# A change to a kernel

A Trainium2 kernel in Tile for eight cores. Each change is traced through the code before it is run; then its result is given, and at the end why.

## The inputs

From the reference program:

~~~python
kernel_name = 'mk_decoder_postln_d1_seqx_r4_52bafe'
~~~

The reference program's inputs, by name, type and shape, before any split over the cores:

~~~text
x: bfloat16 [2, 1024, 256]
ctx_1024: bfloat16 [2, 64, 256]
L0_attn_W_in: bfloat16 [256, 64]
L0_attn_b_in: bfloat16 [64]
L0_attn_W_gate: bfloat16 [256, 256]
L0_attn_b_gate: bfloat16 [256]
L0_attn_W_out: bfloat16 [256, 256]
L0_attn_b_out: bfloat16 [256]
L0_attn_A: bfloat16 [64, 64]
L0_attn_Bm: bfloat16 [64, 64]
L0_attn_C: bfloat16 [256, 64]
L0_attn_D: bfloat16 [256, 64]
L0_xattn_Wq: bfloat16 [256, 256]
L0_xattn_bq: bfloat16 [256]
L0_xattn_Wk: bfloat16 [256, 256]
L0_xattn_bk: bfloat16 [256]
L0_xattn_Wv: bfloat16 [256, 256]
L0_xattn_bv: bfloat16 [256]
L0_xattn_Wo: bfloat16 [256, 256]
L0_xattn_bo: bfloat16 [256]
L0_ffn_Wr: bfloat16 [256, 8]
L0_ffn_br: bfloat16 [8]
L0_ffn_W_up: bfloat16 [4, 256, 682]
L0_ffn_b_up: bfloat16 [4, 682]
L0_ffn_W_down: bfloat16 [8, 682, 256]
L0_ffn_b_down: bfloat16 [8, 256]
~~~

## The kernel

This version passes the check below.

~~~python
import numpy as np
import ml_dtypes
import concourse.bass as bass
from concourse import mybir
A = mybir.AluOpType
ACTF = mybir.ActivationFunctionType
AX = mybir.AxisListType
ET = mybir.EngineType
dt = mybir.dt
F32 = dt.float32
BF = dt.bfloat16
GROUPS = [list(range(8))]
EPS = 1e-5
F = 682
CAP = 256.0
ROUNDS = 6
def input_shard_spec():
    return {
        "x": ("core_a", ("core_b", "hbm"), None),
        "ctx_1024": ("core_a", None, None),
    }
def _tables():
    ident = np.eye(128, dtype=np.float32)
    ones = np.ones((128, 128), np.float32)
    mask = np.zeros((128, 8), np.float32)
    for p in range(128):
        mask[p, p // 16] = 0.25
    selc = np.zeros((128, 16), np.float32)
    for p in range(128):
        selc[p, p % 16] = 1.0
    small = np.concatenate([ident, ones, mask, selc], 1)
    sel = np.zeros((16, 1024), np.float32)
    for b in range(8):
        for m in range(128):
            sel[2 * b + m // 64, b * 128 + m] = -1.0
    pm = np.zeros((8, 64, 24), np.float32)
    for c in range(8):
        for d in range(3):
            j = c - 1 - d
            if j >= 0 and j // 4 == c // 4:
                pm[c, :, d * 8 + j] = 1.0
    f = np.zeros((ROUNDS, 16))
    df = np.zeros((ROUNDS, 16))
    i = np.arange(16)
    f[0] = 2.0 ** (-64 + 4 * (i + 1))
    f[1] = 2.0 ** (4 * (i + 1) / 17.0)
    w = 2.0 ** (4 / 17.0) - 1
    for r in range(2, ROUNDS):
        f[r] = 1 + w * (i + 1) / 17.0
        w = w / 17.0 * (1 + 2.0 ** -16)
    for r in range(ROUNDS):
        df[r] = f[r] - np.concatenate([[2.0 ** -64 if r == 0 else 1.0], f[r][:-1]])
    add = np.concatenate([np.tile((f[2:] - 1).T, (8, 1)), np.tile(df[2:].reshape(1, -1), (128, 1))], 1)
    tf = np.concatenate([np.tile(f.T, (8, 1)), np.tile(df.reshape(1, -1), (128, 1)), add], 1)
    bf = ml_dtypes.bfloat16
    return small.astype(bf), sel.astype(bf), pm.astype(bf), tf.astype(np.float32)
def kernel(tc, ins, outs):
    nc = tc.nc
    out = outs[0]
    small_np, sel_np, pm_np, f32_np = _tables()
    small_d = nc.inline_tensor(small_np, name="tab_small")
    sel_d = nc.inline_tensor(sel_np, name="tab_sel")
    pm_d = nc.inline_tensor(pm_np, name="tab_pm")
    f32_d = nc.inline_tensor(f32_np, name="tab_f32")
    V, S, G, T = nc.vector, nc.scalar, nc.gpsimd, nc.tensor
    NTF = f32_np.shape[1]
    with tc.sbuf_pool(name="sbuf", bufs=1) as sb, tc.psum_pool(name="ps", bufs=7) as pp, tc.psum_pool(name="pd", bufs=1) as pd:
        def t_(shape, dtype, name):
            return sb.tile(shape, dtype, name=name)
        def ps(shape, dtype=F32):
            return pp.tile(shape, dtype, name="bank", tag="bank")
        def mm(o, lhsT, rhs, start, stop):
            T.matmul(o, lhsT=lhsT, rhs=rhs, start=start, stop=stop, skip_group_check=True)
        def flat(ap):
            return ap.rearrange("p a b -> p (a b)")
        x_sb = t_([128, 2, 256], BF, "x_sb")
        tab = t_([128, 280], BF, "tab")
        win = t_([128, 2, 64], BF, "win")
        ch1 = t_([64, 128], BF, "ch1")
        bm = t_([128, 64], BF, "bm")
        cd = t_([128, 2, 128], BF, "cd")
        wg = t_([128, 2, 256], BF, "wg")
        wo1 = t_([128, 2, 256], BF, "wo1")
        ctx = t_([64, 256], BF, "ctx")
        wq = t_([128, 2, 256], BF, "wq")
        wk = t_([128, 2, 256], BF, "wk")
        wv = t_([128, 2, 256], BF, "wv")
        wo2 = t_([128, 2, 256], BF, "wo2")
        wr = t_([128, 2, 8], BF, "wr")
        wup = t_([128, 4, 2, F], BF, "wup")
        wdn = t_([128, 4, 5, 2, 256], BF, "wdn")
        wdl = t_([128, 8, 256], BF, "wdl")
        wupl = t_([128, 2, 2, 128], BF, "wupl")
        brow = t_([26, 128], BF, "brow")
        bul = t_([2, 128], BF, "bul")
        brw = t_([128, 5, 256], BF, "brw")
        pm = t_([64, 3, 8], BF, "pm")
        zz = t_([128, 512], BF, "zz")
        V.memset(zz[:], 0.0)
        V.memset(brw[:, 3], 0.0)
        sel = t_([128, 1024], BF, "sel")
        G.memset(sel[:], 0.0)
        tf = t_([128, NTF], F32, "tf")
        def kt(a):
            return a[:, :].rearrange("(k p) f -> p k f", p=128)
        def row(a):
            return a[:].unsqueeze(0)
        ld = nc.sync.dma_start
        ld(out=ch1[:, 0:64], in_=ins["L0_attn_A"][:, :])
        ld(out=tab[:], in_=small_d[:, :])
        ld(out=x_sb[:], in_=ins["x"][0].rearrange("(t p) h -> p t h", p=128))
        ld(out=bm[64:128, :], in_=ins["L0_attn_Bm"][:, :])
        ld(out=win[:], in_=kt(ins["L0_attn_W_in"]))
        ld(out=brw[0:1, 3, 0:64], in_=row(ins["L0_attn_b_in"]))
        ld(out=cd[:, :, 0:64], in_=kt(ins["L0_attn_C"]))
        ld(out=cd[:, :, 64:128], in_=kt(ins["L0_attn_D"]))
        ld(out=wg[:], in_=kt(ins["L0_attn_W_gate"]))
        pid = nc.sync.partition_id()
        ld(out=pm[:], in_=pm_d[bass.ds(pid, 1), :, :].rearrange("o p f -> (o p) f"))
        ld(out=ctx[:], in_=ins["ctx_1024"][0])
        ld(out=wk[:], in_=kt(ins["L0_xattn_Wk"]))
        ld(out=wv[:], in_=kt(ins["L0_xattn_Wv"]))
        ld(out=wo1[:], in_=kt(ins["L0_attn_W_out"]))
        V.memset(bul[:], 0.0)
        V.memset(brw[:, 0:3], 0.0)
        V.memset(brw[:, 4], 0.0)
        gd = nc.gpsimd.dma_start
        gd(out=brow[0:2, :], in_=ins["L0_attn_b_gate"][:].rearrange("(k p) -> k p", p=128))
        gd(out=brow[2:4, :], in_=ins["L0_xattn_bq"][:].rearrange("(k p) -> k p", p=128))
        gd(out=brow[4:6, :], in_=ins["L0_xattn_bk"][:].rearrange("(k p) -> k p", p=128))
        gd(out=brow[6:26, :], in_=ins["L0_ffn_b_up"][:, 0:640].rearrange("g (k p) -> g k p", p=128))
        for h in range(2):
            gd(out=bul[:, 64 * h:64 * h + 42], in_=ins["L0_ffn_b_up"][:, 640:F].rearrange("(q h) f -> h q f", h=2)[h])
        gd(out=brw[0:1, 0, :], in_=row(ins["L0_attn_b_out"]))
        gd(out=brw[0:1, 1, :], in_=row(ins["L0_xattn_bv"]))
        gd(out=brw[0:1, 2, :], in_=row(ins["L0_xattn_bo"]))
        ld(out=wq[:], in_=kt(ins["L0_xattn_Wq"]))
        ld(out=sel[0:16], in_=sel_d[:, :])
        ld(out=wo2[:], in_=kt(ins["L0_xattn_Wo"]))
        ld(out=brw[0:1, 4, 0:8], in_=row(ins["L0_ffn_br"]))
        ld(out=wr[:], in_=kt(ins["L0_ffn_Wr"]))
        ld(out=tf[:], in_=f32_d[:, :])
        ident = tab[:, 0:128]
        ones = tab[:, 128:256]
        hmask = tab[:, 256:264]
        selc = tab[:, 264:280]
        i64 = tab[0:64, 0:64]
        i64h = tab[64:128, 64:128]
        e_send = t_([64, 16], BF, "e_send")
        e_recv = t_([64, 8, 16], BF, "e_recv")
        p_send = t_([128, 256], F32, "p_send")
        p_recv = t_([128, 256], F32, "p_recv")
        th_send = t_([128, 8], F32, "th_send")
        th_recv = t_([128, 8, 8], F32, "th_recv")
        o_send = t_([128, 2, 256], BF, "o_send")
        o_recv = [t_([128, 8, 256], BF, f"o_recv{i}") for i in range(2)]
        neghalf = t_([128, 1], F32, "neghalf")
        V.memset(neghalf[:], -0.5)
        epst = t_([128, 1], F32, "epst")
        V.memset(epst[:], EPS)
        vbd = t_([128, 8, 34], BF, "vbd")
        V.memset(e_send[:], 0.0)
        V.memset(vbd[:], 0.0)
        V.memset(vbd[0:64, :, 16:17], 1.0)
        V.memset(vbd[64:128, :, 33:34], 1.0)
        mid = [t_([128, 5, 256], BF, f"mid{g}") for g in range(4)]
        midl = [t_([128, 256], BF, f"midl{g}") for g in range(2)]
        V.memset(th_send[:], 0.0)
        mxt = [t_([128, 128], BF, f"mx{t}") for t in range(2)]
        for t in range(2):
            G.memset(mxt[t][:], 0.0)
        with tc.collective(replica_groups=GROUPS,
                           shared_outs=[e_recv[:], p_recv[:], th_recv[:], o_recv[0][:], o_recv[1][:]], sems=5) as cc:
            s_e, s_p, s_t, s_o0, s_o1 = cc.sems
            s_o = [s_o0, s_o1]
            def aux():
                return pd.tile([128, 512], F32, name="dm", tag="dm")
            dm_ps = aux()
            def warm(n):
                mm(dm_ps[:, 0:n], zz[:, 0:128], zz[:, 0:n], True, True)
            man = tc.manual_schedule(engines={ET.PE, ET.Activation, ET.DVE, ET.Pool, ET.SP})
            man.__enter__()
            identf = t_([128, 128], F32, "identf")
            pw = t_([64, 4, 64], BF, "pw")
            tri = t_([64, 2, 64], BF, "tri")
            tru = {4: tri[:, 0], 16: tri[:, 1], 64: pw[:, 3]}
            aa = {1: ch1[:, 0:64], 64: pw[:, 1], 128: pw[:, 2]}
            att = {1: ch1[:, 64:128]}
            for n in (2, 4, 8, 16, 32, 256):
                aa[n] = t_([64, 64], BF, f"a{n}")[:]
            for n in (2, 4, 8, 16, 32, 64, 128, 256, 512):
                att[n] = t_([64, 64], BF, f"at{n}")[:]
            def chain(n):
                p0 = ps([64, 64])
                mm(p0[:], att[n], aa[n], True, True)
                V.tensor_copy(aa[2 * n], p0[:])
                p1 = ps([64, 64])
                mm(p1[:], aa[n], att[n], True, True)
                S.activation(att[2 * n], p1[:], ACTF.Copy)
            def triple(n):
                p_ = ps([64, 64])
                mm(p_[:], att[n], aa[2 * n], True, True)
                V.tensor_copy(tru[n], p_[:])
            G.tensor_copy(pw[:, 0], i64)
            G.tensor_copy(identf[:], ident)
            G.memset(wdl[:], 0.0)
            G.memset(wupl[:], 0.0)
            for g in range(2):
                G.memset(midl[g][:], 1.0)
            dumb = t_([128, 1], F32, "dumb")
            S.activation(dumb[:], neghalf[:], ACTF.Tanh)
            ta_ps = ps([64, 64], BF)
            T.transpose(ta_ps[:], aa[1], i64)
            V.tensor_copy(att[1], ta_ps[:])
            xT = t_([128, 2, 256], BF, "xT")
            def x_t(k):
                xt_ps = ps([128, 256], BF)
                for t in range(2):
                    T.transpose(xt_ps[:, t * 128:(t + 1) * 128], x_sb[:, t, k * 128:(k + 1) * 128], ident)
                if k == 0:
                    V.tensor_copy(xT[:, k], xt_ps[:])
                else:
                    S.activation(xT[:, k], xt_ps[:], ACTF.Copy)
            tb_ps = ps([64, 64], BF)
            T.transpose(tb_ps[:], bm[64:128, :], i64h)
            gt = t_([64, 5, 64], BF, "gt")
            S.activation(gt[:, 0], tb_ps[:], ACTF.Copy)
            chain(1)
            x_t(0)
            x_t(1)
            ba = t_([128, 4, 64], BF, "ba")
            b0_ps = ps([128, 64])
            mm(b0_ps[64:128], gt[:, 0], aa[1], True, True)
            S.activation(ba[64:128, 1], b0_ps[64:128], ACTF.Copy)
            b1_ps = ps([64, 64])
            mm(b1_ps[:], aa[1], gt[:, 0], True, True)
            V.tensor_copy(gt[:, 1], b1_ps[:])
            ut = t_([128, 256], BF, "ut")
            u_ps = [ps([128, 128]), ps([128, 128])]
            for h in range(2):
                hs = slice(h * 128, (h + 1) * 128)
                mm(u_ps[h][64:128, :], win[:, 0], xT[:, 0, hs], True, False)
                mm(u_ps[h][64:128, :], win[:, 1], xT[:, 1, hs], False, False)
                mm(u_ps[h][64:128, :], brw[:, 3, 0:64], ones, False, True)
            chain(2)
            V.tensor_copy(ut[64:128, 0:128], u_ps[0][64:128, :])
            S.activation(ut[64:128, 128:256], u_ps[1][64:128, :], ACTF.Copy)
            b2_ps = ps([128, 2, 64])
            mm(b2_ps[64:128, 0], gt[:, 0], aa[2], True, False)
            mm(b2_ps[64:128, 1], gt[:, 1], aa[2], False, True)
            V.tensor_copy(ba[64:128, 2:4], b2_ps[64:128])
            u4 = ut[64:128, :].rearrange("p (c i) -> p c i", i=4)
            def blocks(p_, src, ws, dst):
                for i in (3, 2, 1, 0):
                    mm(p_[:], ws[i], src[:, :, i], i == 3, i == 0)
                V.tensor_copy(dst, p_[:])
            cdT = t_([128, 256], BF, "cdT")
            cd_ps = ps([128, 256], BF)
            for d in range(2):
                T.transpose(cd_ps[:, d * 128:(d + 1) * 128], cd[:, d], ident)
            chain(4)
            S.activation(cdT[:], cd_ps[:], ACTF.Copy, scale=0.5)
            e1 = t_([64, 64], BF, "e1")
            blocks(ps([64, 64]), u4, [ba[64:128, 3], ba[64:128, 2], ba[64:128, 1], bm[64:128, :]], e1[:])
            e1v = e1[:].rearrange("p (c i) -> p c i", i=4)
            chain(8)
            triple(4)
            g_ps = ps([64, 3, 64])
            mm(g_ps[:, 0], aa[2], gt[:, 0], True, False)
            mm(g_ps[:, 1], aa[2], gt[:, 1], False, False)
            mm(g_ps[:, 2], aa[1], att[2], False, True)
            bcol = t_([128, 28], F32, "bcol")
            b_ps = ps([128, 32], BF)
            T.transpose(b_ps[:, 0:26], brow[:], ident[0:26, 0:26])
            T.transpose(b_ps[:, 26:28], bul[:], ident[0:2, 0:2])
            V.tensor_copy(bcol[:], b_ps[:, 0:28])
            bg2 = t_([128, 2], F32, "bg2")
            V.tensor_scalar(bg2[:], bcol[:, 0:2], 0.5, None, A.mult)
            chain(16)
            e2 = t_([64, 16], BF, "e2")
            blocks(ps([64, 16]), e1v, [tru[4], aa[8], aa[4], i64], e2[:])
            e2v = e2[:].rearrange("p (c i) -> p c i", i=4)
            triple(16)
            chain(32)
            V.tensor_copy(gt[:, 2:5], g_ps[:])
            h_ps = ps([64, 128])
            h3_ps, h2_ps, h1_ps = h_ps[:, 0:4], h_ps[:, 16:32], h_ps[:, 64:128]
            def local(p_, ev, w1, w2, start):
                pv = p_.rearrange("p (b j) -> p b j", j=4)
                mm(pv[:, :, 1:4], i64, ev[:, :, 0:3], start, False)
                mm(pv[:, :, 2:4], w1, ev[:, :, 0:2], False, False)
                mm(pv[:, :, 3:4], w2, ev[:, :, 0:1], False, False)
            local(h1_ps, e1v, aa[4], aa[8], True)
            blocks(ps([64, 4]), e2v, [tru[16], aa[32], aa[16], i64], e_send[:, 0:4])
            cc.remote_dma_broadcast_einops(e_recv[:], e_send[:], remote_sem=s_e, repeat="R p f -> S p R f")
            local(h2_ps, e2v, aa[16], aa[32], False)
            bc = t_([128, 4, 256], BF, "bc")
            bcp = {}
            def bcs(k):
                bcp[k] = p_ = ps([128, 256])
                mm(p_[0:64], [att[1], att[2], gt[:, 4], att[4]][k], cdT[0:64], True, True)
                mm(p_[64:128], gt[:, k], cdT[0:64], True, True)
            def bce(k):
                p_ = bcp[k]
                if k % 2:
                    S.activation(bc[:, k], p_[:], ACTF.Copy)
                elif k:
                    V.tensor_copy(bc[:, k], p_[:])
                else:
                    V.tensor_tensor(bc[64:128, k], p_[64:128], cdT[64:128], A.add)
                    S.activation(bc[0:64, k], p_[0:64], ACTF.Copy)
            chain(64)
            bcs(0)
            cx_ps = ps([128, 2, 64], BF)
            for k in range(2):
                T.transpose(cx_ps[:, k], ctx[:, k * 128:(k + 1) * 128], i64)
            ctxT = t_([128, 2, 2, 64], BF, "ctxT")
            S.activation(ctxT[:], cx_ps[:].unsqueeze(2).to_broadcast([128, 2, 2, 64]), ACTF.Copy)
            chain(128)
            triple(64)
            bcs(1)
            bce(0)
            bcs(2)
            p5 = ps([64, 64])
            mm(p5[:], aa[256], att[256], True, True)
            S.activation(att[512], p5[:], ACTF.Copy)
            bce(1)
            bce(2)
            bcs(3)
            bce(3)
            tg = t_([128, 2, 256], BF, "tg")
            gp = {}
            def gate_mm(d, ks=range(2)):
                if 0 in ks:
                    gp[d] = ps([128, 256])
                for k in ks:
                    mm(gp[d][:], wg[:, k, d * 128:(d + 1) * 128], xT[:, k], k == 0, k == 1)
            def gate_act(d):
                S.activation(tg[:, d], gp[d][:], ACTF.Tanh, bias=bg2[:, d:d + 1], scale=0.5)
            e3 = e_send
            mm(h3_ps[:, 1:4], i64, e3[:, 0:3], False, False)
            mm(h3_ps[:, 2:4], aa[64], e3[:, 0:2], False, False)
            mm(h3_ps[:, 3:4], aa[128], e3[:, 0:1], False, False)
            w3 = [t_([64, 4, 64], BF, f"w3_{d}") for d in range(2)]
            kbd = t_([128, 2, 8, 64], BF, "kbd")
            kT = t_([128, 2, 64], BF, "kT")
            kp = []
            def ctx_k():
                for d in range(2):
                    k_ps = ps([128, 64])
                    for k in range(2):
                        mm(k_ps[:], wk[:, k, d * 128:(d + 1) * 128], ctxT[:, k, 0], k == 0, k == 1)
                    kp.append(k_ps)
            def mk_kbd(d):
                    G.tensor_tensor(kbd[:, d], kT[:, d].unsqueeze(1).to_broadcast([128, 8, 64]),
                                    hmask.unsqueeze(2).to_broadcast([128, 8, 64]), A.mult)
            def wcarry(d, n):
                p_ = ps([64, 256])
                mm(p_[:], att[n], flat(pw[:]), True, True)
                if d == 0:
                    V.tensor_copy(flat(w3[d][:]), p_[:])
                else:
                    S.activation(flat(w3[d][:]), p_[:], ACTF.Copy)
            wcarry(0, 256)
            ctx_k()
            def ctx_v():
                vv_ps = ps([128, 256])
                for k in range(2):
                    mm(vv_ps[:], ctxT[:, k].rearrange("p a b -> p (a b)"), wv[:, k], k == 0, False)
                mm(vv_ps[:], ones, brw[:, 1], False, True)
                vv3 = vv_ps[:].rearrange("p (b c) -> p b c", c=32)
                def evac():
                    S.activation(vbd[0:64, :, 0:16], vv3[0:64, :, 0:16], ACTF.Copy)
                    S.activation(vbd[64:128, :, 17:33], vv3[64:128, :, 16:32], ACTF.Copy)
                return evac
            y_ps = [ps([128, 256]) for d in range(2)]
            yv = [y_ps[d][:].rearrange("p (c i) -> p c i", i=4) for d in range(2)]
            def y_local(d, ks=range(4)):
                ds = slice(d * 128, (d + 1) * 128)
                if 0 in ks:
                    mm(y_ps[d][:], bc[64:128, 0, ds], ut[64:128, :], True, False)
                for k in [k for k in ks if k]:
                    mm(yv[d][:, :, k:4], bc[64:128, k, ds], u4[:, :, 0:4 - k], False, False)
            cc.wait_inc(s_e, 16, acquire=[e_recv[:]])
            c_ps = ps([64, 8])
            for i, w in ((3, i64), (2, aa[64]), (1, aa[128]), (0, tru[64])):
                mm(c_ps[:], w, e_recv[:, :, i], i == 3, i == 0)
            wcarry(1, 512)
            sm = t_([64, 3, 8], F32, "sm")
            V.tensor_tensor(sm[:], c_ps[:].unsqueeze(1).to_broadcast([64, 3, 8]), pm[:], A.mult)
            s3 = t_([64, 3], BF, "s3")
            with nc.allow_low_precision("one non-zero term"):
                V.tensor_reduce(s3[:], sm[:], AX.X, A.add)
            for d in range(2):
                V.tensor_scalar(kT[:, d], kp[d][:], bcol[:, 4 + d:5 + d], None, A.add)
                mk_kbd(d)
            scrap = t_([64, 128], BF, "scrap")
            ld(out=scrap[:], in_=e_recv[:].rearrange("p a b -> p (a b)"))
            for g in range(4):
                ld(out=wup[:, g], in_=ins["L0_ffn_W_up"][g].rearrange("(k p) f -> p k f", p=128))
                for e in range(2):
                    ld(out=wdn[:, g, :, e, :],
                       in_=ins["L0_ffn_W_down"][2 * g + e, 0:640, :].rearrange("(t p) h -> p t h", p=128))
                if g == 0:
                    for q in range(4):
                        h = 64 * (q % 2)
                        ld(out=wdl[h:h + 42, 2 * q:2 * q + 2],
                           in_=ins["L0_ffn_W_down"][2 * q:2 * q + 2, 640:F, :].rearrange("e p h -> p e h"))
                    ld(out=wdl[106:107], in_=ins["L0_ffn_b_down"][:, :].unsqueeze(0))
            y_local(0)
            for d in range(3):
                for b in range(4):
                    w = pw[:, b] if d == 0 else w3[d - 1][:, b]
                    mm(h3_ps[:, b:b + 1], w, s3[:, d:d + 1], False, d == 2 and b == 3)
            h3 = t_([64, 4], BF, "h3")
            V.tensor_copy(h3[:], h3_ps)
            y_local(1, (0,))
            h2v = h2_ps.rearrange("p (b j) -> p b j", j=4)
            for j, w in enumerate((i64, aa[16], aa[32], tru[16])):
                mm(h2v[:, :, j], w, h3[:], False, j == 3)
            h2 = t_([64, 16], BF, "h2")
            V.tensor_copy(h2[:], h2_ps)
            y_local(1, (1, 2, 3))
            h1v = h1_ps.rearrange("p (b j) -> p b j", j=4)
            for j, w in enumerate((i64, aa[4], aa[8], tru[4])):
                mm(h1v[:, :, j], w, h2[:], False, j == 3)
            h1 = t_([64, 64], BF, "h1")
            V.tensor_copy(h1[:], h1_ps)
            for d in range(2):
                gate_mm(d)
                gate_act(d)
                for i in range(4):
                    mm(yv[d][:, :, i], bc[0:64, i, d * 128:(d + 1) * 128], h1[:], False, i == 3)
            S.preload_act_table_set("natural_log_exp_and_others")
            def ln_stats(src):
                st = sb.tile([128, 6], F32, name="st", bufs=6)
                mv = sb.tile([128, 2], F32, name="mv", bufs=6)
                V.bn_stats(st[:], src)
                V.bn_aggr(mv[:], st[:])
                return mv
            def ln_rstd(mv):
                lv = sb.tile([128, 1], F32, name="lv", bufs=6)
                rs = sb.tile([128, 1], F32, name="rs", bufs=6)
                S.activation(lv[:], mv[:, 1:2], ACTF.Ln, bias=epst[:])
                S.activation(rs[:], lv[:], ACTF.Exp, scale=-0.5)
                return rs
            def ln_nm(mv, rs):
                nm = sb.tile([128, 1], F32, name="nm", bufs=4)
                G.tensor_scalar(nm[:], mv[:, 0:1], rs[:], -1.0, A.mult, A.mult)
                return nm
            def ln_apply(src, dst, mv, rs, on_act):
                if not on_act:
                    V.tensor_scalar(dst, src, mv[:, 0:1], rs[:], A.subtract, A.mult)
                else:
                    nm = ln_nm(mv, rs)
                    S.activation(dst, src, ACTF.Identity, bias=nm[:], scale=rs[:])
            def transpose_tok(src, dst, eng, dtype=BF, dst32=None):
                p_ = ps([128, 2, 128], dtype)
                for k in range(2):
                    T.transpose(p_[:, k], src[:, k * 128:(k + 1) * 128], ident if dtype == BF else identf[:])
                if dst32 is not None:
                    S.activation(dst32, p_[:], ACTF.Copy)
                if eng is V:
                    V.tensor_copy(dst, p_[:])
                else:
                    S.activation(dst, p_[:], ACTF.Copy)
            yg = t_([128, 2, 256], BF, "yg")
            x1 = t_([128, 2, 256], F32, "x1")
            x1T = t_([128, 2, 256], BF, "x1T")
            x2 = t_([128, 2, 256], F32, "x2")
            x2Tf = t_([128, 2, 256], F32, "x2Tf")
            wrf = t_([128, 2, 8], F32, "wrf")
            G.tensor_copy(wrf[:], wr[:])
            x2T = t_([128, 2, 256], BF, "x2T")
            qT = t_([128, 2, 256], BF, "qT")
            TS = [slice(0, 128), slice(128, 256)]
            TT = range(2)
            for d in range(2):
                V.scalar_tensor_tensor(yg[:, d], tg[:, d], 1.0, y_ps[d][:], A.add, A.mult)
            r_ps = []
            for t in TT:
                r_ps.append(ps([128, 256]))
                mm(r_ps[t][:], ident, x_sb[:, t], True, False)
                mm(r_ps[t][:], ones, brw[:, 0], False, False)
                for d in range(2):
                    mm(r_ps[t][:], yg[:, d, TS[t]], wo1[:, d], False, d == 1)
            v_evac = ctx_v()
            mv = [ln_stats(r_ps[t][:]) for t in TT]
            rs = [ln_rstd(mv[t]) for t in TT]
            for _ in range(3):
                warm(512)
            x1b = t_([128, 2, 256], BF, "x1b")
            x1lo = t_([128, 2, 256], BF, "x1lo")
            nms = [ln_nm(mv[t], rs[t]) for t in TT]
            for t in TT:
                ln_apply(r_ps[t][:], x1b[:, t], mv[t], rs[t], False)
            for t in TT:
                S.activation(x1[:, t], r_ps[t][:], ACTF.Identity, bias=nms[t][:], scale=rs[t][:])
            for t in TT:
                G.tensor_tensor(x1lo[:, t], x1[:, t], x1b[:, t], A.subtract)
            transpose_tok(x1b[:, 0], x1T[:, :, TS[0]], V)
            warm(256)
            def qproj(t):
                for d in range(2):
                    q_ps = ps([128, 128])
                    for k in range(2):
                        mm(q_ps[:], wq[:, k, d * 128:(d + 1) * 128], x1T[:, k, TS[t]], k == 0, k == 1)
                    S.activation(qT[:, d, TS[t]], q_ps[:], ACTF.Identity, bias=bcol[:, 2 + d:3 + d])
            mx = mxt
            mT = [t_([128, 128], BF, f"mT{t}") for t in TT]
            pT = [t_([128, 8, 128], BF, f"pT{t}") for t in TT]
            def scores(t, d):
                s_ps = ps([128, 8, 64])
                mm(flat(s_ps[:]), qT[:, d, TS[t]], flat(kbd[:, d]), True, True)
                V.tensor_reduce(mx[t][:, d * 8:(d + 1) * 8], s_ps[:], AX.X, A.max)
            sp = {}
            def st_main(t, d):
                sp[t, d] = ps([128, 4, 128])
                for b in range(4):
                    mm(sp[t, d][:, b], flat(kbd[:, d, 2 * b:2 * b + 2]), qT[:, d, TS[t]], b == 0, False)
            def st_max(t, d):
                for b in range(4):
                    mm(sp[t, d][:, b], sel[:, (d * 4 + b) * 128:(d * 4 + b + 1) * 128], mT[t][:], False, b == 3)
                S.activation(pT[t][:, d * 4:(d + 1) * 4], sp[t, d][:], ACTF.Exp)
            def mx_t(t, eng):
                m_ps = ps([128, 128], BF)
                T.transpose(m_ps[:], mx[t][:], ident)
                if eng is V:
                    V.tensor_copy(mT[t][:], m_ps[:])
                else:
                    S.activation(mT[t][:], m_ps[:], ACTF.Copy)
            rc = [t_([128, 16], F32, f"rc{t}") for t in TT]
            on = [t_([128, 256], BF, f"on{t}") for t in TT]
            oT = [t_([128, 2, 128], BF, f"oT{t}") for t in TT]
            def pv(t):
                o_ps = ps([128, 16, 17])
                for b in range(8):
                    mm(flat(o_ps[:, 2 * b:2 * b + 2]), pT[t][:, b], vbd[:, b], b == 0, b == 7)
                V.reciprocal(rc[t][:], o_ps[:, :, 16])
                V.tensor_tensor(on[t][:].rearrange("p (a b) -> p a b", b=16), o_ps[:, :, 0:16],
                                rc[t][:].unsqueeze(2).to_broadcast([128, 16, 16]), A.mult)
            transpose_tok(x1b[:, 1], x1T[:, :, TS[1]], V)
            qproj(0)
            scores(0, 0)
            scores(0, 1)
            qproj(1)
            v_evac()
            scores(1, 0)
            scores(1, 1)
            mx_t(0, S)
            st_main(0, 0)
            st_main(0, 1)
            st_max(0, 0)
            st_max(0, 1)
            mx_t(1, V)
            st_main(1, 0)
            st_main(1, 1)
            st_max(1, 0)
            st_max(1, 1)
            pv(0)
            r2 = [None, None]
            def resid(t):
                r2[t] = ps([128, 256])
                mm(r2[t][:], ident, x1b[:, t], True, False)
                mm(r2[t][:], ident, x1lo[:, t], False, False)
                mm(r2[t][:], ones, brw[:, 2], False, False)
            resid(0)
            pv(1)
            transpose_tok(on[0][:], oT[0][:], S)
            resid(1)
            for d in range(2):
                mm(r2[0][:], oT[0][:, d], wo2[:, d], False, d == 1)
            transpose_tok(on[1][:], oT[1][:], V)
            for d in range(2):
                mm(r2[1][:], oT[1][:, d], wo2[:, d], False, d == 1)
            mv = [ln_stats(r2[t][:]) for t in TT]
            rs = [ln_rstd(mv[t]) for t in TT]
            for _ in range(4):
                warm(512)
            x2b = t_([128, 2, 256], BF, "x2b")
            for t in TT:
                ln_apply(r2[t][:], x2b[:, t], mv[t], rs[t], False)
            for t in TT:
                ln_apply(r2[t][:], x2[:, t], mv[t], rs[t], True)
            for t in TT:
                transpose_tok(x2b[:, t], x2T[:, :, TS[t]], V)
                warm(512)
            for t in TT:
                transpose_tok(x2[:, t], x2Tf[:, :, TS[t]], S, F32)
            lm = t_([128, 2], F32, "lm")
            le = t_([128, 2, 8], F32, "le")
            lsum = t_([128, 2], F32, "lsum")
            lr = t_([128, 2], F32, "lr")
            P16 = t_([128, 2, 128], F32, "P16")
            P = P16[:].rearrange("p t (e a) -> p t e a", a=16)[:, :, :, 0]
            l_ps = aux()[:, 0:16].rearrange("p (t e) -> p t e", t=2)
            def router():
                for t in TT:
                    mm(l_ps[:, t], ones, brw[:, 4, 0:8], t == 0, False)
                    for k in range(2):
                        mm(l_ps[:, t], x2Tf[:, k, TS[t]], wrf[:, k], False, k == 1)
                V.tensor_reduce(lm[:], l_ps, AX.X, A.max, negate=True)
                for t in TT:
                    S.activation(le[:, t], l_ps[:, t], ACTF.Exp, bias=lm[:, t:t + 1], accum_out=lsum[:, t:t + 1])
                V.reciprocal(lr[:], lsum[:])
                for t in TT:
                    V.tensor_scalar(P16[:, t].rearrange("p (e a) -> p e a", a=16),
                                    le[:, t].unsqueeze(2).to_broadcast([128, 8, 16]), lr[:, t:t + 1], None, A.mult)
            if True:
                ffo = t_([128, 2, 6, 256], BF, "ffo")
                acc = [t_([128, 256], F32, f"acc{t}") for t in TT]
                gtw = t_([128, 2, 8], F32, "gtw")
                half = {}
                pend = []
                def flush():
                    for o, i, b in pend:
                        S.activation(o, i, ACTF.Silu, bias=b)
                    pend.clear()
                def ubank(pair):
                    if not pair:
                        return ps([128, 256])[:], True
                    if "u" in half:
                        return half.pop("u")[:, 1], False
                    half["u"] = ps([128, 2, 256])
                    return half["u"][:, 0], True
                def up(g, f, pair=False):
                    u_, first = ubank(pair)
                    for k in range(2):
                        mm(u_, wup[:, g, k, f * 128:f * 128 + 128], x2T[:, k], first and k == 0, k == 1)
                    pend.append((mid[g][:, f], u_, bcol[:, 6 + g * 5 + f:7 + g * 5 + f]))
                    if not pair:
                        flush()
                def upl(q, pair=False):
                    u_, first = ubank(pair)
                    for k in range(2):
                        mm(u_, wupl[:, q, k], x2T[:, k], first and k == 0, k == 1)
                    pend.append((midl[q][0:106], u_[0:106], bcol[0:106, 26 + q:27 + q]))
                    if not pair:
                        flush()
                for g in range(4):
                    G.tensor_copy(wupl[:, g // 2, :, 64 * (g % 2):64 * (g % 2) + 42], wup[:, g, :, 640:F])
                hold = {}
                def down(g, t, f):
                    if f == 0:
                        hold[g, t] = ps([128, 2, 256])
                    d_ = hold[g, t]
                    if f < 5:
                        mm(flat(d_[:]), mid[g][:, f, TS[t]], flat(wdn[:, g, f]), f == 0, False)
                    else:
                        mm(flat(d_[:]), midl[g // 2][0:107, TS[t]], flat(wdl[0:107, 2 * g:2 * g + 2]), False, True)
                    if f == 5 and g < 3:
                        S.activation(flat(ffo[:, t, 2 * g:2 * g + 2]), flat(d_[:]), ACTF.Copy)
                def down1(g, t, e):
                    d_ = ps([128, 256])
                    hold[g, t, e] = d_
                    for f in range(6):
                        l = mid[g][:, f, TS[t]] if f < 5 else midl[g // 2][0:107, TS[t]]
                        r = wdn[:, g, f, e] if f < 5 else wdl[0:107, 2 * g + e]
                        mm(d_[:], l, r, f == 0, f == 5)
                def combine(t, es):
                    for e in es:
                        src = ffo[:, t, e] if e < 6 else hold[3, 0][:, e - 6] if t == 0 else hold[3, 1, e - 6][:]
                        prev = x2[:, t] if e == 0 else acc[t][:]
                        V.scalar_tensor_tensor(acc[t][:], src, gtw[:, t, e:e + 1], prev, A.mult, A.add)
                gated = t_([128, 4, 256], F32, "gated")
                def side(es):
                    for e in es:
                        S.activation(gated[:, e], ffo[:, 1, e], ACTF.Identity, scale=gtw[:, 1, e:e + 1])
                        G.tensor_tensor(acc[1][:], gated[:, e], x2[:, 1] if e == 0 else acc[1][:], A.add)
                def send_p():
                    pt_ps = aux()[:, 0:256]
                    for t in TT:
                        T.transpose(pt_ps[:, TS[t]], P16[:, t], identf[:])
                    V.tensor_copy(p_send[:], pt_ps)
                    cc.remote_dma_broadcast_einops(p_recv[:], p_send[:], remote_sem=s_p, rearrange="R (S a) f -> S (R a) f")
                    cc.wait_inc(s_p, 16, acquire=[p_recv[:]])
                    count(tf[:, 0:1])
                scr = t_([128, 256], BF, "scr")
                st8 = {}
                NA = ROUNDS - 2
                grid = t_([128, NA + 16 * NA], F32, "grid")
                def count(thr, dlt=None):
                    cnt = sb.tile([128, 1], BF, name="cnt", bufs=2)
                    with nc.allow_low_precision("counts to 256 are exact"):
                        if dlt is None:
                            V.tensor_scalar(scr[:], p_recv[:], thr, 0.0, A.is_ge, A.add, accum_out=cnt[:])
                        else:
                            V.scalar_tensor_tensor(scr[:], p_recv[:], dlt, thr.to_broadcast([128, 256]), A.subtract, A.is_ge,
                                                   accum_out=cnt[:])
                    st8["cnt"] = cnt
                def search(r):
                    c_ = aux()[:, 0:16]
                    mm(c_, st8["cnt"][:].to_broadcast([128, 128]), selc, True, True)
                    dlt = sb.tile([128, 1], F32, name="dlt", bufs=2)
                    junk = sb.tile([128, 16], F32, name="junk", bufs=2)
                    k = ROUNDS + 16 * r
                    inc = tf[:, k:k + 16] if r < 2 else grid[:, NA + 16 * (r - 2):NA + 16 * (r - 1)]
                    V.scalar_tensor_tensor(junk[:], c_, CAP, inc, A.is_ge, A.mult, accum_out=dlt[:])
                    lo = sb.tile([128, 1], F32, name="lo", bufs=3)
                    base = 2.0 ** -64 if r == 0 else 1.0
                    if r == ROUNDS - 1:
                        V.tensor_tensor(th_send[:, 0:1], dlt[:], st8["lo"][:], A.add)
                        cc.remote_dma_broadcast_einops(th_recv[:], th_send[:], remote_sem=s_t, repeat="R p f -> S p R f")
                        return
                    nxt = sb.tile([128, 1], F32, name="nxt", bufs=2)
                    if r < 2:
                        thr = sb.tile([128, 1], F32, name="thr", bufs=2)
                        V.tensor_scalar(thr[:], dlt[:], base, tf[:, 1:2] if r == 0 else st8["nxt"][:], A.add, A.mult)
                        count(thr[:])
                    else:
                        count(st8["nxt"][:], dlt[:])
                    if r == 0:
                        V.tensor_scalar(lo[:], dlt[:], base, None, A.add)
                        V.tensor_tensor(nxt[:], lo[:], tf[:, 2:3], A.mult)
                    elif r == 1:
                        V.tensor_scalar(lo[:], dlt[:], base, st8["lo"][:], A.add, A.mult)
                        V.tensor_scalar(grid[:], tf[:, NTF - NA * 17:NTF], lo[:], None, A.mult)
                        V.tensor_tensor(nxt[:], lo[:], grid[:, 1:2], A.add)
                    else:
                        V.tensor_tensor(lo[:], dlt[:], st8["lo"][:], A.add)
                        if r + 2 < ROUNDS:
                            V.tensor_tensor(nxt[:], lo[:], grid[:, r:r + 1], A.add)
                    st8["lo"], st8["nxt"] = lo, nxt
                def gates():
                    cc.wait_inc(s_t, 16, acquire=[th_recv[:]])
                    gm = t_([128, 2, 8], F32, "gm")
                    V.tensor_tensor(gm[:], P, th_recv[:, :, 0].unsqueeze(1).to_broadcast([128, 2, 8]), A.is_ge)
                    V.tensor_tensor(gtw[:], gm[:], P, A.mult)
                U = lambda g: [(up, (g, f)) for f in range(5)]
                D = lambda g: [(down, (g, t, f)) for f in range(6) for t in TT]
                def mix(a, b, n):
                    o = []
                    b = list(b)
                    for i, x in enumerate(a):
                        o.append(x)
                        if i % n == n - 1 and b:
                            o.append(b.pop(0))
                    return o + b
                up(0, 0, True)
                up(0, 1, True)
                router()
                for f in range(2, 5):
                    up(0, f, True)
                upl(0, True)
                up(1, 0, True)
                up(1, 1, True)
                flush()
                send_p()
                for f in (2, 3):
                    up(1, f, True)
                flush()
                up(1, 4)
                ops = mix(D(0), U(2) + [(upl, (1,))], 2) + mix(D(1), U(3), 2) + [(down, (g, t, f)) for g, t in ((2, 0), (2, 1), (3, 0)) for f in range(6)]
                ins_at = {}
                for r, i in enumerate((4, 9, 14, 18, 22, 26)):
                    ins_at[i] = lambda r=r: search(r)
                for i, (fn, a) in enumerate(ops):
                    if i in ins_at:
                        ins_at[i]()
                    fn(*a)
                    if (fn, a) == (down, (1, 1, 5)):
                        gates()
                        side((0, 1))
                    if (fn, a) == (down, (2, 0, 5)):
                        side((2, 3))
                S.preload_act_table_set("natural_log_exp_and_others")
                down1(3, 1, 0)
                down1(3, 1, 1)
                combine(0, range(6))
                combine(1, (4, 5))
                combine(0, (6, 7))
                mv0 = ln_stats(acc[0][:])
                rs0 = ln_rstd(mv0)
                combine(1, (6,))
                ln_apply(acc[0][:], o_send[:, 0], mv0, rs0, False)
                cc.remote_dma_broadcast_einops(o_recv[0][:], o_send[:, 0], remote_sem=s_o[0], repeat="R p f -> S p R f")
                combine(1, (7,))
                mv1 = ln_stats(acc[1][:])
                rs1 = ln_rstd(mv1)
                ln_apply(acc[1][:], o_send[:, 1], mv1, rs1, False)
                cc.remote_dma_broadcast_einops(o_recv[1][:], o_send[:, 1], remote_sem=s_o[1], repeat="R p f -> S p R f")
                outr = out[:, :, :].rearrange("b (c t p) h -> t p (b c) h", t=2, p=128)
                for t in TT:
                    cc.wait_inc(s_o[t], 16, acquire=[o_recv[t][:]])
                    for c in range(2):
                        q = nc.sync if c == 0 else nc.scalar
                        q.dma_start(out=outr[t, :, 4 * c:4 * c + 4], in_=o_recv[t][:, 4 * c:4 * c + 4])
            man.__exit__(None, None, None)
~~~

## The check

Each version is built for the chip and then run in the instruction-level simulator with its race detector on. The run must end, and the outputs must be finite and agree with the reference within bounds. A version can fail by a data race, a semaphore race, a deadlock, NaN or inf, wrong values, a read of memory that it has not written, or a refusal by the build. The simulator fills memory that was never written with NaN and refuses most reads of bytes that still belong to an earlier tile. Tile gives a tile its slot at its first write; tiles of one tag take their slots in the order in which the code first writes them, while other ready work may be reordered; a deadlock over slots is found when the kernel is built.

## Change 1, to the kernel above

~~~diff
--- before.py
+++ after.py
@@ -2,6 +2,7 @@
 import ml_dtypes
 import concourse.bass as bass
 from concourse import mybir
+from concourse.replica_groups import get_cc_xor_peer_info
 A = mybir.AluOpType
 ACTF = mybir.ActivationFunctionType
 AX = mybir.AxisListType
@@ -667,6 +668,18 @@
                     for e in es:
                         S.activation(gated[:, e], ffo[:, 1, e], ACTF.Identity, scale=gtw[:, 1, e:e + 1])
                         G.tensor_tensor(acc[1][:], gated[:, e], x2[:, 1] if e == 0 else acc[1][:], A.add)
+                def gather(t):
+                    for arm in tc.SwitchCoreId([ET.Pool], n=128):
+                        r = arm.logical % 8
+                        base = arm.logical - r
+                        if r:
+                            to = get_cc_xor_peer_info(arm.logical, r, node_id_4=arm.node_id_4)
+                            cc.remote_dma(o_recv[t][:, r], o_send[:, t], remote_sem=s_o[t], pid=to.peer_pid,
+                                          routing_id=to.peer_routing_id, dma_engine_mask=to.peer_dma_mask)
+                        else:
+                            n = sum(bin(get_cc_xor_peer_info(base + q, q, node_id_4=arm.node_id_4).peer_dma_mask).count("1")
+                                    for q in range(1, 8))
+                            cc.wait_inc(s_o[t], n, acquire=[o_recv[t][:]])
                 def send_p():
                     pt_ps = aux()[:, 0:256]
                     for t in TT:
@@ -773,16 +786,15 @@
                 rs0 = ln_rstd(mv0)
                 combine(1, (6,))
                 ln_apply(acc[0][:], o_send[:, 0], mv0, rs0, False)
-                cc.remote_dma_broadcast_einops(o_recv[0][:], o_send[:, 0], remote_sem=s_o[0], repeat="R p f -> S p R f")
+                gather(0)
                 combine(1, (7,))
                 mv1 = ln_stats(acc[1][:])
                 rs1 = ln_rstd(mv1)
                 ln_apply(acc[1][:], o_send[:, 1], mv1, rs1, False)
-                cc.remote_dma_broadcast_einops(o_recv[1][:], o_send[:, 1], remote_sem=s_o[1], repeat="R p f -> S p R f")
+                gather(1)
                 outr = out[:, :, :].rearrange("b (c t p) h -> t p (b c) h", t=2, p=128)
                 for t in TT:
-                    cc.wait_inc(s_o[t], 16, acquire=[o_recv[t][:]])
-                    for c in range(2):
-                        q = nc.sync if c == 0 else nc.scalar
-                        q.dma_start(out=outr[t, :, 4 * c:4 * c + 4], in_=o_recv[t][:, 4 * c:4 * c + 4])
+                    nc.scalar.dma_start(out=outr[t, :, 0:1], in_=o_send[:, t:t + 1])
+                    nc.sync.dma_start(out=outr[t, :, 1:4], in_=o_recv[t][:, 1:4])
+                    nc.scalar.dma_start(out=outr[t, :, 4:8], in_=o_recv[t][:, 4:8])
             man.__exit__(None, None, None)
~~~

### Trace

1. The hunks, in order.
 - Import of `get_cc_xor_peer_info`: a build-time helper, no memory.
 - New `gather(t)`: a Pool switch over 128 core ids. It touches `o_send[:, t]`, `o_recv[t][:, r]` and `s_o[t]`.
 - The two `remote_dma_broadcast_einops` calls on `o_recv[0]` and `o_recv[1]` become `gather(0)` and `gather(1)`.
 - The tail loses `cc.wait_inc(s_o[t], 16, ...)`. Three DMAs per t now store `o_send[:, t:t+1]` to block 0, `o_recv[t][:, 1:4]` to blocks 1..3 and `o_recv[t][:, 4:8]` to blocks 4..7.
 - No new tile, PSUM bank, tag or semaphore.

2. Destination of each send. The line is `to = get_cc_xor_peer_info(arm.logical, r, ...)` with `r = arm.logical % 8`. Read as the name says, the peer is the id XOR r.
 - Logical 1: r=1, peer 0. Logical 5: r=5, peer 0. Logical 7: r=7, peer 0.
 - Logical 13: r=5, base 8, peer 13^5=8, which is the base of that group.
 Every non-base core therefore sends to the base core of its eight, into slot r. This is a gather to one core, where the removed call delivered each core's block to all eight.

3. Could two senders hit the same bytes? Sender r writes `o_recv[t][:, r]`, a 256-column bf16 block in 128 partitions. Values 1..7 are distinct, and t selects a different tile. No overlap; slot 0 is neither sent nor read.

4. Semaphore counts on the base core. The wait there is `cc.wait_inc(s_o[t], n, ...)`, where n sums the set bits of `peer_dma_mask` over q=1..7, evaluated as `get_cc_xor_peer_info(base + q, q, ...)`. That is the same call sender q makes for itself, with `node_id_4` from the same node, so n follows the senders' own masks.
 - The old wait was 16 over eight sources, which is two per source; with two-bit masks n would be 14, the base itself sending nothing. The disagreement with 16 is explained by seven senders whose masks need not be the broadcast's.
 - Whether `remote_dma` adds exactly one per mask bit is in the builder and is not printed. The Trainium skill's DMA page says that each participating engine posts one strongly ordered increment after its data, which agrees with counting engines.
 - Can a partial set meet the wait? n is the full sum, and `s_o[0]` and `s_o[1]` are separate, so t=1 completions cannot fill t=0's count. Closed.

5. Could the Pool wait on the base core deadlock? The Pool order there is: wait on `s_o[0]`, then wait on `s_o[1]`.
 - Between them the code issues `combine(1, (7,))`, `ln_stats`, `ln_rstd`, `ln_apply(..., False)`. The first is `V.scalar_tensor_tensor`, the stats are V, the rstd is `S.activation`, and `on_act` False means `V.tensor_scalar`. None needs Pool; `ln_nm`, which uses G, is not reached.
 - The other cores need `th_recv` from the base core, but that was sent in `search(5)`, before `gates()`, long before `gather(0)`. Pool's `side` additions also precede it.
 No cycle.

6. Source ordering. `ln_apply(acc[0][:], o_send[:, 0], ...)` precedes `gather(0)`, and the t=1 write goes to the other half of `o_send`. The send reads what V wrote, a dependency of the kind Tile follows through tile accesses. Nothing writes `o_send[:, t]` again, so the later ACT store is only a second reader. Closed by the absence of any later write line.

7. Reads on the base core. Blocks 1..3 and 4..7 are read from `o_recv[t]` after the arm's wait with `acquire=[o_recv[t][:]]`; block 0 comes from its own `o_send`. The shapes agree: `outr[t, :, 0:1]` is [128, 1, 256] and `o_send[:, t:t+1]` is [128, 1, 256]; the other counts are 3 and 4. Block c of the old result was source core c, and source 0 is now local. On the base core all eight blocks are right.

8. Operand legality. SP and ACT plain bf16 SBUF-to-DRAM DMAs, no cast. The remote DMA is issued from Pool on SBUF. No DMA transpose is in this kernel, as all transposes are `T.transpose`, so the skill's hang of crossbar transposes with remote writes does not apply.

9. Reads on cores 1..7. The stores stand outside the switch, so every core runs
 `nc.sync.dma_start(out=outr[t, :, 1:4], in_=o_recv[t][:, 1:4])`
 and the 4:8 store. Who writes those bytes on core 3?
 - The tile is created by `t_([128, 8, 256], BF, f"o_recv{i}")` with no memset.
 - The removed broadcast was its only local filler; by step 2 no arm sends to core 3.
 - Core 3's own `remote_dma` names `o_recv[t][:, r]`, but the write lands at peer 0.
 - No `cc.wait_inc` stands in core 3's arm, since only the `else` arm has one.
 So blocks 1..7 of core 3's output come from SBUF that is never written. No later write to the same `out` range follows.

10. Also on core 3, `outr[t, :, 0:1]` receives core 3's own block, where block 0 belongs to core 0. This would be a finite wrong value beside the unwritten data. The same holds for cores 1..7 at t=0 and t=1.

11. Does the check see those outputs? The printed check says that outputs must be finite and agree with the reference, without limiting this to one core. `input_shard_spec` shards inputs only, and the passing kernel gave every core the full output. The harness's choice of which core's `out` is compared is not printed. If only the base core's is compared, step 7 gives a right result, and the deliberate one-sided gather fits that case.

12. Weighing. Counts, order, slots and engine queues close. Certain on every schedule is step 9: seven cores copy unwritten SBUF, filled with NaN by the simulator, into their outputs. A plain DMA copy carries the NaN to `out`, so non-finite output is the form expected; step 10's wrong block is masked by it. The main uncertainty is whether only the base core is compared. The forecast is NaN in the outputs of cores 1..7.

Verdict before the run: it produces NaN or inf (chance of passing: 42 in 100).

### Result

The version read memory that it had not written, or went out of bounds.

~~~text
concourse.bass_interp.WorkerFailure: Worker process crashed during simulation: 3 (exit code 1), 5 (exit code 1), 7 (exit code 1)
Worker 3 raised RuntimeError: Attempt to read data for sbuf tensor o_recv0_172 (id: 38) accessed memory that's uninitialized
(The other workers' errors are in this exception's `raised`, and on stderr.)
~~~

## Trying a fix

Step 9 found this fault. `o_recv0` is the tile of `gather(0)`, filled only on a base core, and the stores stand outside the switch. The repair confines them to the base core, which also removes step 10's wrong block.

~~~diff
--- before.py
+++ after.py
@@ -794,7 +794,9 @@
                 gather(1)
                 outr = out[:, :, :].rearrange("b (c t p) h -> t p (b c) h", t=2, p=128)
-                for t in TT:
-                    nc.scalar.dma_start(out=outr[t, :, 0:1], in_=o_send[:, t:t + 1])
-                    nc.sync.dma_start(out=outr[t, :, 1:4], in_=o_recv[t][:, 1:4])
-                    nc.scalar.dma_start(out=outr[t, :, 4:8], in_=o_recv[t][:, 4:8])
+                for arm in tc.SwitchCoreId([ET.SP, ET.Activation], n=128):
+                    if arm.logical % 8 == 0:
+                        for t in TT:
+                            nc.scalar.dma_start(out=outr[t, :, 0:1], in_=o_send[:, t:t + 1])
+                            nc.sync.dma_start(out=outr[t, :, 1:4], in_=o_recv[t][:, 1:4])
+                            nc.scalar.dma_start(out=outr[t, :, 4:8], in_=o_recv[t][:, 4:8])
             man.__exit__(None, None, None)
~~~

Only a base core now reads `o_recv[t]`, after the count announced in the Pool switch, so no core reads unwritten SBUF. Seven cores leave `out` untouched. The largest risk is that the check compares or tests those outputs too; then a one-core gather cannot pass. A smaller one is a switch over SP and Activation with empty arms. The mask sums and increments also have yet to be shown right on the base core. Chance of passing: 52 in 100.

The patched version passed the check.

The run confirms that no core reads unwritten `o_recv[t]` any more, and that the base core's counts let its stores finish with right values; the patched version was not run on a chip. It cures the fault, keeps the one-core gather and adds a second switch on SP and Activation. It gives up any result on the other seven cores, whose `out` stays unwritten; the check accepts that, which settles the forecast's main doubt.

## Why change 1 failed

The deciding rule, from the check and the message, is that a plain DMA's read of unwritten SBUF bytes is refused at the read itself. `cc.wait_inc` here executes nothing itself: it declares a count that later reads of its `acquire=` buffer wait for, and the join pads arms lacking it, so a count cannot stand in for a writer.

Before the change, every core's broadcast wrote its block on all eight cores, and the 16 counts, two per sender, guarded the reads.

On a chip the stores of the other cores would copy stale bytes into outputs that the passing patched version shows need not be right.

The trace in hindsight. Step 9 decided it, and it holds. The forecast had the cause right but the form of the failure wrong.

Step 12, "A plain DMA copy carries the NaN to `out`", is false: the simulator refused the read, so that copy did not complete.

Step 5, "wait on `s_o[0]`, then wait on `s_o[1]`" as Pool order, is false: `cc.wait_inc` here executes nothing and holds no engine. Its no-cycle finding stands.

Step 4's increment per mask bit rested on builder code left out; the passing run agrees with it. Step 11's doubt is settled by the patched version, which stores nothing on seven cores, yet passes.

To carry over. When a broadcast becomes a gather to one core, list every read of the receive tile that still runs on all cores, and find who writes those bytes on a core that receives nothing; the simulator refuses a plain DMA's read of them itself, even if that core's output is not compared.
